# A change to a kernel

A Trainium2 kernel in raw Bass. Each change is traced through the code before it is run; then its result is given, and at the end why.

## The inputs

From the reference program:

~~~python
kernel_name = 'mk_audio_tower_d1_tok_audfeat768_r4_405c2b'
~~~

The reference program's inputs, by name, type and shape:

~~~text
x: float32 [4, 1024, 192]
L0_tok_w_dw: float32 [192, 1, 7]
L0_tok_b_dw: float32 [192]
L0_tok_w_pw: float32 [192, 192, 1]
L0_tok_b_pw: float32 [192]
L0_tok_gamma: float32 [192]
L0_tok_beta: float32 [192]
L0_attn_Wq: float32 [192, 192]
L0_attn_Wk: float32 [192, 192]
L0_attn_Wv: float32 [192, 192]
L0_attn_Wo: float32 [192, 192]
L0_ffn_Wg: float32 [192, 8]
L0_ffn_bg: float32 [8]
L0_ffn_W1: float32 [8, 192, 768]
L0_ffn_b1: float32 [8, 768]
L0_ffn_W2: float32 [8, 768, 192]
L0_ffn_b2: float32 [8, 192]
L0_ffn_Wv: float32 [192]
L0_ffn_bv: float32 []
L0_ffn_Wm: float32 [192]
L0_ffn_bm: float32 []
L0_ffn_Wo: float32 [2, 192]
L0_ffn_bo: float32 [192]
L0_ffn_bk_scale: float32 []
~~~

## The kernel

This version passes the check below. Parts that the changes do not touch are left out, as marked.

~~~python
from contextlib import ExitStack
import concourse.bass as bass
from concourse import mybir
P = 128
F32 = mybir.dt.float32
I32 = mybir.dt.int32
BF16 = mybir.dt.bfloat16
ALU = mybir.AluOpType
ACT = mybir.ActivationFunctionType
# ... lines 10 to 15 stand in the diff
NT = N // P
TT = B * NT
NC = D // 2 + 1
NS = D // 2 - 1
NF = NT // 2
QT = N // 4
HEADS, HD = 12, 16
QUAD = 32
HG = HEADS // 4
# ... lines 25 to 27 left out
Q_PART = ((0,), (1,), (2,), (0, 1))
K_PART = ((0, 1), (0, 1), (0, 1), (2,))
# ... lines 30 to 39 stand in the diff
SLOT_TILES = TT + E - 1
EARLY = TT - NT
SURE = -(-(EARLY * P - E * (P - 1)) // P)
PASSES = (slice(0, EARLY), slice(EARLY, TT))
KEEP = int(N * (1.0 - 0.6))
LCH = 32
CH = N // LCH
GR = 4
SL = LCH // GR
LEVELS = CH.bit_length() - 1
# ... lines 50 to 57 left out
class Steps:
    def __init__(self, eng, sem):
        self.eng, self.sem, self.count = eng, sem, 0
    def mark(self, ins):
        ins.then_inc(self.sem, 1)
        self.count += 1
        return ins
    def settle(self, but=0):
        self.eng.wait_ge(self.sem, self.count - but)
    def then(self, ins):
        self.mark(ins)
        self.settle()
# ... lines 70 to 72 left out
def build(nc, t):
    with ExitStack() as ctx:
        def sb(name, shape, dt=F32):
            return ctx.enter_context(nc.sbuf_tensor(name, shape, dt))
        def sem(name):
            return ctx.enter_context(nc.semaphore(name))
        ring = [ctx.enter_context(nc.psum_tensor(f"ring{i}", [P, 2, 512], F32)) for i in range(2)]
        att_all = ctx.enter_context(nc.psum_tensor("att", [P, HG, 512], F32))
        att = [att_all[:, i, :] for i in range(HG)]
        misc = ctx.enter_context(nc.psum_tensor("misc", [P, 512], F32))
        def squares(u):
            j, heads = UNITS[u]
            return (prob if len(heads) == 2 else prob4)[:, u % 4, :, 0:N - P * j]
# ... lines 86 to 95 stand in the diff
        wk = sb("wk", [DC, 2, D])
        wv = sb("wv", [DC, 2, D])
        wo = sb("wo", [DC, 2, D])
        ident = sb("ident", [P, P])
# ... lines 100 to 102 left out
        pref = sb("pref", [P, HG * HC4])
# ... lines 104 to 110 left out
        b1t = sb("b1t", [P, E * HC])
        w2 = sb("w2", [P, E * HC * D])
# ... lines 113 to 127 stand in the diff
        q_stack, k_stack = stacks[:, 0, :, :], stacks[:, 1, :, :]
        idle = sb("idle", [P, 2 * P], BF16)
        wvrow = sb("wvrow", [P, D])
        bvcol = sb("bvcol", [P, 1])
# ... lines 132 to 139 stand in the diff
        xnT = sb("xnT", [DC + 1, 2, N])
        x2T = sb("x2T", [DC + 1, 2, N])
# ... lines 142 to 144 left out
        q_parts, k_parts = ([area[0:DC, i * N:i * N + N].bitcast(BF16).rearrange("p (c n) -> p c n", c=2)
                             for i in range(PARTS)] for area in (q_area, k_area))
# ... lines 147 to 153 stand in the diff
        attended = probs[:, 0:NT * D].rearrange("p (a h d) -> p a h d", a=2, d=HD)
        att_tok = probs[:, 0:NT * D].rearrange("p (t d) -> p t d", d=D)
        att_T = probs[0:DC, S:S + 2 * N].rearrange("p (c n) -> p c n", c=2)
        projected = att_all[:, 0:2, 0:2 * D].rearrange("p a (i d) -> p a i d", i=2)
        oT = sb("oT", [P, HG, N])
# ... lines 159 to 165 left out
        nz = sb("nz", [P, NT])
# ... lines 167 to 185 left out
        at = 2 * 2 * P
# ... lines 187 to 227 left out
        unit = [scan_tab[:, LEVELS * P + 16 * i:LEVELS * P + 16 * i + 16] for i in range(LEVELS)]
# ... lines 229 to 241 left out
        s_x = sem("x_loaded")
# ... lines 243 to 247 left out
        zeroed, idle_zeroed = sem("buffers_zeroed"), sem("idle_operand_zeroed")
        conv_done = sem("conv_done")
        taps_ready, tap_sums_done, tap_sums_copied = sem("taps_ready"), sem("tap_sums_done"), sem("tap_sums_copied")
        pw_done = sem("pointwise_done")
        pool_done = sem("pooled_done")
        col_done = sem("channel_dft_done")
        gh_zeroed, gh_copied = sem("gh_zeroed"), sem("gh_copied")
        row_done = sem("token_dft_done")
        a_copied = sem("cosine_part_copied")
        y_done = sem("y_done")
# ... lines 258 to 263 left out
        xt_done = sem("xn_transposed")
# ... lines 265 to 272 left out
        av_done = sem("weights_used")
# ... lines 274 to 276 left out
        back_done, back_copied = sem("attention_turned_back"), sem("attention_turned_back_copied")
# ... lines 278 to 280 left out
        dve_step, pool_step, act_step = sem("dve_step"), sem("pool_step"), sem("act_step")
# ... lines 282 to 313 left out
        CONV = [(wdw, "w_dw"), (vec2, "vec2"), (ident, "ident")]
        FRONT = [(wpw, "w_pw"), (dft_c, "dft_c"), (cos_n, "cos_n"), (sin_n, "sin_n")]
# ... lines 316 to 320 left out
        TILE_PAIRS = (SLOT_TILES - 1) // 2
        LAST_PAIR = TILE_PAIRS - 1
# ... lines 323 to 330 stand in the diff
            front(1)
            attend(0)
# ... lines 333 to 339 left out
        def store_out(eng, odd):
            for i in range(2):
                for b in range(odd, B, 2):
                    eng.wait_ge(out_ready, B * i + b + 1)
                    first = NT * b + 2 * i
                    eng.dma_start(t["out"][P * first:P * first + 2 * P, :].rearrange("(n p) d -> p n d", p=P),
                                  h_all[:, first:first + 2, :]).then_inc(s_out, 16)
        @block.sync
        def _(sp):
            def load(dst, name, s):
# ... lines 350 to 358 stand in the diff
            for dst, name in ATTN:
                load(dst, name, s_wa)
# ... lines 361 to 364 left out
            def project(b):
                def store_parts(dram_, parts, ready, out):
                    for i in range(PARTS):
# ... lines 368 to 370 left out
                        for o in range(2):
                            sp.dma_start(dram_[i, :, 6 * o:6 * o + 6, :].rearrange("d h n -> d (h n)"),
                                         parts[i][:, o, :]).then_inc(out, 16)
# ... lines 374 to 376 left out
                if b > 0:
                    sp.wait_ge(s_done, NU * b)
                def load_rows(dst, dram_, parts):
                    if len(parts) == 1:
                        src = dram_[parts[0]].rearrange("d h n -> d (h n)")[:, None, :].to_broadcast(
                            [HD, 2, HEADS * N])
                    else:
                        src = dram_[0:2].rearrange("i d h n -> d i (h n)")
                    sp.dma_start(dst.rearrange("p h n -> p (h n)"), src).then_inc(s_stack, 16)
# ... lines 386 to 400 left out
            sp.wait_ge(row_done, B)
            sp.wait_ge(conv_done, 2 * B)
            sp.wait_ge(s_stack, 16 * STACK_LOADS * B)
            sp.dma_start(w2[:], t["w2"]).then_inc(s_w2, 16)
            sp.wait_ge(s_done, NU * B)
            sp.dma_start(w1b, t["w1b"]).then_inc(s_w1b, 16)
            sp.wait_ge(wo_done, B)
            sp.dma_start(b2, t["b2"].to_broadcast([P, E * D])).then_inc(s_w2, 16)
            sp.wait_ge(xt_done, 2 * B)
# ... lines 410 to 413 left out
            def load_meta(part, first, last):
                sp.dma_start(meta[:, first:last, :], xs_dram[P * first:P * last, D:ROW].rearrange(
                    "(t p) k -> p t k", p=P)).then_inc(s_meta[part], 16)
# ... lines 417 to 429 left out
            sp.wait_ge(conv_done, 2 * B)
            sp.wait_ge(pw_done, 2 * B)
            sp.dma_start(wide[:], sc_dram[None, :].to_broadcast([P, B * N])).then_inc(s_sc_in, 16)
# ... lines 433 to 456 left out
        @block.gpsimd
# ... lines 458 to 467 stand in the diff
            def project(b):
                pass
            def attend(b):
                for n in range(NU):
                    pool.wait_ge(sq_done, NU * b + n + 1)
                    diag = squares(n)[:, :, 0:P]
                    nc.gpsimd.affine_select(diag, diag, [[0, len(UNITS[n][1])], [1, P]], ALU.is_ge, minus_one,
# ... lines 475 to 477 left out
            for n, tiles in enumerate(PASSES):
# ... lines 479 to 492 left out
                store_slots(i, i % 2)
# ... lines 494 to 513 stand in the diff
                        turned(done)
                if b == 0:
                    act.wait_ge(s_wa, 16 * len(ATTN))
                for n in range(NU):
                    j, heads = UNITS[n]
                    act.wait_ge(s_done, NU * b + n + 1)
                    if n == 0 and b > 0:
                        act.wait_ge(wo_done, b)
                    if n >= 4 or b > 0:
                        act.wait_ge(av_done, NU * b + n - 3)
                    bank = (ring if len(heads) == 2 else ring4)[n % 2]
                    nc.scalar.activation(squares(n), bank[:, :, 0:N - P * j], ACT.Square,
                                         bias=ones[:, 0:1], scale=0.25).then_inc(sq_done, 1)
                    if b == B - 1 and n == 3:
# ... lines 528 to 534 stand in the diff
            def turned_back(b):
                act.wait_ge(back_done, b + 1)
# ... lines 537 to 544 stand in the diff
                    act.wait_ge(xt_done, 2 * b + c + 1)
                    nc.scalar.activation(xnT[0:DC, c, :], ring[0][0:DC, c, :], ACT.Copy).then_inc(xt_copied, 1)
                if b > 0:
                    sums(b - 1)
                for s, part, ready1, ready2, rest_ready, r, out in (
# ... lines 550 to 554 left out
                    nc.scalar.activation(part[0][:], ring[r][0:DC, :, :], ACT.Copy).then_inc(ready1, 1)
                    act.wait_ge(rest_ready, b + 1)
                    nc.scalar.activation(part[1][:], rest, ACT.Copy).then_inc(ready2, 1)
                act.wait_ge(v_done, b + 1)
                if b == 0:
                    act.wait_ge(zeroed, 2)
                else:
                    act.wait_ge(av_done, NU * b)
                nc.scalar.activation(va[:, :, :, 0:HD],
                                     ring4[1][:, :, 0:D].rearrange("p t (h d) -> p t h d", d=HD),
                                     ACT.Copy).then_inc(v_copied, 1)
# ... lines 566 to 568 left out
                nc.scalar.activation(pref[0:NT, :], misc[0:NT, 2 * P:2 * P + HG * HC4], ACT.Copy
                                     ).then_inc(pre_copied, 1)
# ... lines 571 to 583 stand in the diff
            def turned(b):
# ... lines 585 to 589 left out
                nc.scalar.activation((xnT, x2T)[b % 2][0:DC, :, :], turn_bank(b)[0:DC, :, :],
                                     ACT.Copy).then_inc(t2_copied, 1)
# ... lines 592 to 595 left out
            def copy_slots(i, slot):
                act.wait_ge(xst_done, i + 1)
                ahead(act, up_done, i - 1)
                nc.scalar.activation(xsT[slot][:], att[slot][:, 0:2 * P].rearrange("p (c n) -> p c n", c=2),
                                     ACT.Copy).then_inc(xst_copied, 1)
# ... lines 601 to 624 left out
        @block.vector
# ... lines 626 to 652 stand in the diff
                st.settle()
                for i in range(NT):
                    st.mark(nc.vector.bn_aggr(mv[:, i, :], stats[:, i, :]))
                st.settle()
# ... lines 657 to 659 left out
                for _ in range(RSQRT_ROUNDS):
                    st.then(nc.vector.tensor_tensor(nz[:], ny[:], ny[:], ALU.mult))
                    st.then(nc.vector.scalar_tensor_tensor(nz[:], nz[:], -0.5, nx[:], ALU.mult, ALU.mult))
                    st.then(nc.vector.scalar_tensor_tensor(ny[:], nz[:], 1.5, ny[:], ALU.add, ALU.mult))
                for i in range(NT):
                    st.mark(nc.vector.tensor_scalar(dst(i), src(i), mv[:, i, 0:1], ny[:, i:i + 1],
# ... lines 666 to 697 stand in the diff
                    dve.wait_ge(s_wa, 16 * len(ATTN))
                else:
                    dve.wait_ge(xt_done, 2 * b)
                hb = h_all[:, NT * b:NT * b + NT, :]
                g3 = gamma[:, None, :].to_broadcast([P, NT, D])
                b3 = beta[:, None, :].to_broadcast([P, NT, D])
                st.then(nc.vector.tensor_tensor(hb, y[:], g3, ALU.mult))
                st.then(nc.vector.tensor_tensor(hb, hb, b3, ALU.add))
                layernorm(lambda i: h_all[:, NT * b + i, :], lambda i: xn[:, i, :])
                nc.vector.tensor_copy(nz[:, 0:1], xn[:, 0, 0:1]).then_inc(xn_ready, 1)
            def front(b):
                pool(b)
# ... lines 710 to 715 stand in the diff
                if b == 0:
# ... lines 717 to 719 left out
            def project(b):
                for src, part, ready1, rest_ready, ready2, ready3 in (
                        (ring[1], q_parts, q1_ready, q_rest, q2_ready, q3_ready),
                        (ring[0], k_parts, k1_ready, k_rest, k2_ready, k3_ready)):
                    dve.wait_ge(ready1, b + 1)
                    nc.vector.tensor_tensor(rest, src[0:DC, :, :], part[0][:], ALU.subtract
# ... lines 726 to 728 left out
                    nc.vector.tensor_tensor(part[2][:], rest, part[1][:], ALU.subtract).then_inc(ready3, 1)
                    dve.wait_ge(ready3, b + 1)
                if b > 0:
# ... lines 732 to 739 stand in the diff
                    choose(0)
                    place(0)
            def normalise_again(b):
                layernorm(lambda i: h_all[:, NT * b + i, :], lambda i: x2_all[:, NT * b + i, 0:D])
                nc.vector.tensor_copy(nz[:, 0:1], x2_all[:, NT * b, 0:1]).then_inc(x2_ready, 1)
            def divide(b):
                for a in range(2):
                    dve.wait_ge(tok_done, 2 * b + a + 1)
                    st.then(nc.vector.reciprocal(rden[:, a, :], by_token[:, a, :, HD]))
                    nc.vector.tensor_tensor(attended[:, a, :, :], by_token[:, a, :, 0:HD],
                                            rden[:, a, :, None].to_broadcast([P, 2 * HEADS, HD]), ALU.mult
                                            ).then_inc(o_ready, 1)
            def add_attended(b):
                dve.wait_ge(wo_done, b + 1)
                hb = h_all[:, NT * b:NT * b + NT, :].rearrange("p (a i) d -> p a i d", a=2)
                st.then(nc.vector.tensor_tensor(hb, hb, projected, ALU.add))
                nc.vector.tensor_copy(nz[:, 0:1], h_all[:, NT * b, 0:1]).then_inc(attn_added, 1)
# ... lines 757 to 760 left out
            def choose(n):
# ... lines 762 to 771 left out
                V.tensor_tensor(ex[:, tiles, :], le, over(mx), ALU.subtract).then_inc(nd_ready, 1)
# ... lines 773 to 776 left out
            def place(n):
# ... lines 778 to 789 left out
                first = tile_of(excl)[:, :, 0]
# ... lines 791 to 833 left out
                if n == 0:
# ... lines 835 to 843 left out
                    st.then(V.tensor_scalar(over_8, tidx[:], eight[0:1, 0:1], None, ALU.subtract))
# ... lines 845 to 849 left out
                else:
                    st.then(V.tensor_tensor(passed, at_tile(over_8), after[0:1, None, :].to_broadcast(
                        [1, SLOT_TILES + 1, E]), ALU.is_ge))
                    st.then(V.tensor_reduce(te_all, passed, AX, ALU.add))
# ... lines 854 to 870 stand in the diff
                e = dve.value_load(te_i[0:1, bass.ds(i, 1)], min_val=0, max_val=E - 1)
# ... lines 872 to 876 left out
            def count_higher(i):
                b = i // NT
                if i > 1:
                    st.settle(but=1)
# ... lines 881 to 900 left out
            def spread(i):
                part = i - IN_DRAM
# ... lines 903 to 951 left out
            half = B * CH
# ... lines 953 to 959 left out
            for l in range(SL):
                new, one, two = qq[:, l + 2, :, :, :], qq[:, l + 1, :, :, :], qq[:, l, :, :, :]
# ... lines 962 to 967 left out
            for k in range(2):
                src = qq[:, SL + 1 - k, :, :, :]
# ... lines 970 to 1059 left out
        def _(pe):
            def keep_clock(n, bank=att[2]):
                for _ in range(n):
# ... lines 1063 to 1101 stand in the diff
                        nc.tensor.matmul(cosine, cos_n[:, i, P * k:P * k + P], gh[:, i, 0:NC],
                                         start=(i == 0), stop=False)
                    nc.tensor.matmul(cosine, sin_n[:, 0, P * k:P * k + P], gh[:, 0, D:D + NC],
                                     start=False, stop=True)
                    for i in range(NF):
                        last = nc.tensor.matmul(sine, sin_n[:, i, P * k:P * k + P], gh[:, i, NC:D],
                                                start=(i == 0), stop=(i == NF - 1))
                last.then_inc(row_done, 1)
            def project(b):
                pe.wait_ge(xn_ready, b + 1)
                if b > 0:
                    pe.wait_ge(sq_done, NU * b)
                for c in range(2):
# ... lines 1115 to 1117 left out
                    last.then_inc(xt_done, 1)
# ... lines 1119 to 1131 left out
                for i in range(NT):
                    for c in range(2):
                        last = nc.tensor.matmul(ring4[1][:, i, 0:D], xnT[0:DC, c, P * i:P * i + P],
# ... lines 1135 to 1139 left out
                else:
                    keep_clock(8, misc)
                pe.wait_ge(v_copied, b + 1)
                for j in range(NT):
# ... lines 1144 to 1150 stand in the diff
                pe.wait_ge(ot_copied, HG * (b + 1))
                for i in range(NT):
                    at = HG * HC4 * (i % 2)
                    nc.tensor.matmul(att[i // 2][:, at:at + HG * HC4], sel[:, i, :], pref[:], start=True, stop=False)
                    for g in range(HG):
                        last = nc.tensor.matmul(att[i // 2][:, at + HC4 * g:at + HC4 * g + HC4],
                                                oT[:, g, P * i:P * i + P], pick[:], start=False,
                                                stop=(g == HG - 1))
# ... lines 1159 to 1168 left out
            def output(b):
                pe.wait_ge(back_copied, b + 1)
                for i in range(NT):
                    for c in range(2):
                        last = nc.tensor.matmul(projected[:, i // 2, i % 2, :], att_T[:, c, P * i:P * i + P],
                                                wo[:, c, :], start=(c == 0), stop=(c == 1))
                last.then_inc(wo_done, 1)
            def attend(b):
                pe.wait_ge(s_stack, 16 * STACK_LOADS * (b + 1))
                def scores(n):
# ... lines 1179 to 1186 stand in the diff
                        last = nc.tensor.matmul(bank[:, at, 0:N - P * j],
                                                k_stack[:, h, P * j:P * j + P], q_stack[:, h, P * j:N],
                                                start=True, stop=True)
                    last.then_inc(s_done, 1)
                def values(n):
                    j, heads = UNITS[n]
                    if n == 0 and b > 0:
                        pe.wait_ge(attn_added, b)
                    pe.wait_ge(p_ready, NU * b + n + 1)
                    for at, h in enumerate(heads):
# ... lines 1197 to 1216 stand in the diff
                    pe.wait_ge(t2_copied, b - 1)
                for c in range(2):
                    for i in range(NT):
                        last = nc.tensor.transpose(turn_bank(b)[0:DC, c, P * i:P * i + P],
                                                   x2_all[:, NT * b + i, DC * c:DC * c + DC], ident[:])
# ... lines 1222 to 1228 left out
            def logits(b):
                for i in range(NT):
                    at = 16 * (NT * b + i)
                    for c in range(2):
                        last = nc.tensor.matmul(misc[:, at:at + E + 1],
# ... lines 1234 to 1270 stand in the diff
                    pe.wait_ge(ones_rows, 2)
                    turn(0)
# ... lines 1273 to 1281 left out
            pe.wait_ge(sq_done, NU * B)
# ... lines 1283 to 1290 left out
            def turn_slots(i, slot, loads):
# ... lines 1292 to 1294 left out
                nc.tensor.transpose(att[slot][:, P:2 * P], xs[slot][:, P:2 * P], ident[:]).then_inc(xst_done, 1)
# ... lines 1296 to 1342 left out
            nc.tensor.transpose(misc[0:TT, 2 * P:3 * P], score[:], ident[:]).then_inc(st_done, 1)
# ... lines 1344 to 1355 left out
            nc.tensor.transpose(misc[0:TT, 384:384 + P], mask[:], ident[:]).then_inc(mt_done, 1)
# ... lines 1357 to 1364 left out
            for i in range(LEVELS):
                at = (att[0], misc)[i % 2][:, 16 * i:16 * i + 16]
# ... lines 1367 to 1386 left out
            for i in range(2):
                for b in range(B):
                    rows = slice(QUAD * b, QUAD * b + QUAD)
# ... lines 1390 to 1392 left out
def layouts(inp, np):
    a = {k: np.asarray(v) for k, v in inp.items()}
# ... lines 1395 to 1404 stand in the diff
        return w.T.reshape(D, 2, PAIRS, HD).transpose(0, 1, 3, 2).reshape(D, D)
    o["wq"] = chunked(by_dim(a["L0_attn_Wq"]))
    o["wk"] = chunked(by_dim(a["L0_attn_Wk"]))
    o["wv"] = chunked(a["L0_attn_Wv"].T)
    o["wo"] = chunked(a["L0_attn_Wo"].T)
# ... lines 1410 to 1422 stand in the diff
    o["pick"] = (p[:, None] == QUAD * (np.arange(HC4) // HR)[None, :] + (np.arange(HC4) % HR)[None, :]).astype(f)
    o["sel"] = np.broadcast_to(((p[:, None] == np.arange(NT)[None, :]) | (p[:, None] == NT))[:, :, None],
                               (P, NT, P)).astype(f)
    o["pref"] = np.zeros((P, HG * HC4), f)
    o["pref"][NT, HD::HR] = EPS_ATTN
    o["steps"] = np.broadcast_to((np.arange(NT)[None, :] >= np.arange(NT)[:, None]).astype(f), (P, NT, NT)).copy()
    o["ones"] = np.ones((P, P), f)
    o["rev"] = np.broadcast_to(np.arange(E, 0, -1).astype(f), (P, E)).copy()
    o["thr"] = np.broadcast_to((P * np.arange(TT)).astype(f), (P, TT)).copy()
    o["tidx"] = np.arange(SLOT_TILES + 1).astype(f)[None, :]
# ... lines 1433 to 1483 left out
~~~

## The check

Each version is built for the chip and then run in the instruction-level simulator with its race detector on. The run must end, and the outputs must be finite and agree with the reference within bounds. A version can fail by a data race, a semaphore race, a deadlock, NaN or inf, wrong values, a read of memory that it has not written, or a refusal by the build. The simulator fills memory that was never written with NaN and refuses most reads of bytes that still belong to an earlier tile.

## Change 1, to the kernel above

~~~diff
--- before.py
+++ after.py
@@ -10,6 +10,7 @@
 AX = mybir.AxisListType.X
 B, S, D = 4, 1024, 192
 DC = D // 2
+DL = D - 128
 TAPS = 7
 HALO = TAPS // 2
 N = S // 2
@@ -30,10 +31,14 @@
 FOUR = len(Q_PART)
 STACK_LOADS = 2 * FOUR
 PAIRS = HEADS // 2
-UNITS = ([(j, tuple(range(2 * i, 2 * i + 2))) for j in range(2) for i in range(PAIRS)]
-         + [(j, tuple(range(4 * g, 4 * g + 4))) for j in range(2, NT) for g in range(HG)])
+def pair_units(j, g):
+    return [(j, tuple(range(4 * g + 2 * i, 4 * g + 2 * i + 2))) for i in range(2)]
+GROUPS = [pair_units(0, g) for g in range(HG)]
+for g in range(HG):
+    GROUPS += [[(j, tuple(range(4 * g, 4 * g + 4)))] for j in (3, 2)] + [pair_units(1, g)]
+UNITS = [unit for group in GROUPS for unit in group]
 NU = len(UNITS)
-FIRST_QUAD = 2 * PAIRS
+LAST_OF_HEADS = [max(n for n, (j, heads) in enumerate(UNITS) if heads[0] // 4 == g) for g in range(HG)]
 E, HID = 8, 768
 HC = HID // P
 UPS = HC // 2
@@ -86,10 +91,10 @@
         def turn_bank(b):
             return ring[b % 2]
         ring4 = [r[:, :, :].rearrange("p a (b n) -> p (a b) n", b=2) for r in ring]
-        wdw = sb("wdw", [DC, 2, TAPS])
-        vec2 = sb("vec2", [DC, 2, 2])
-        wpw = sb("wpw", [DC, 2, D])
-        dft_c = sb("dft_c", [DC, 2, D])
+        wdw = sb("wdw", [P, 2, TAPS])
+        vec2 = sb("vec2", [P, 2, 2])
+        wpw = sb("wpw", [P, 2, D])
+        dft_c = sb("dft_c", [P, 2, D])
         gamma = sb("gamma", [P, D])
         beta = sb("beta", [P, D])
         wq = sb("wq", [DC, 2, D])
@@ -113,15 +118,19 @@
         cos_n = w2[:, 0:NF * N].rearrange("p (i n) -> p i n", n=N)
         sin_n = w2[:, NF * N:2 * NF * N].rearrange("p (i n) -> p i n", n=N)
         at = 2 * NF * N
-        xin = w2[0:DC, at:at + 2 * (S + 2 * HALO)].rearrange("p (c n) -> p c n", c=2)
+        xin = w2[:, at:at + 2 * (S + 2 * HALO)].rearrange("p (c n) -> p c n", c=2)
         at += 2 * (S + 2 * HALO)
-        even = w2[0:DC, at:at + N].rearrange("p (c n) -> p c n", c=2)
-        odd = w2[0:DC, at + N:at + 2 * N].rearrange("p (c n) -> p c n", c=2)
-        at += 2 * N
+        even, odd = (w2[:, at + 2 * P * i:at + 2 * P * i + 2 * P].rearrange("p (h n) -> p h n", h=2) for i in range(2))
+        at += 4 * P
+        even_s, odd_s = (w2[:, at + P * i:at + P * i + P] for i in range(2))
+        at += 2 * P
         assert at <= E * HC * D
-        def outer_inner(ap, half):
-            quarters = ap.rearrange("p (q n) -> p q n", q=4)
-            return quarters[:, 1:3, :] if half else quarters[:, 0::3, :]
+        def of_parity(ap, h):
+            return ap.rearrange("p (n four) -> p n four", four=4)[:, :, 2 * h:2 * h + 2]
+        def in_pairs(ap):
+            return ap.rearrange("p (n two) -> p n two", two=2)
+        def rows_of(h):
+            return slice(DL * h, DL * h + DL)
         w1b_area = sb("w1b", [P, E * HID])
         w1b = w1b_area[:, 0:E * HID // 2]
         stacks = w1b_area[:].bitcast(BF16).rearrange("p (s h n) -> p s h n", s=2, h=HEADS)
@@ -132,8 +141,10 @@
         scale3 = sb("scale3", [P, 1])
         onecol = sb("onecol", [P, 1])
         wide = sb("wide", [P, 2 * S])
-        conv = wide[0:DC, :].rearrange("p (c n) -> p c n", c=2)
-        pooled = sb("pooled", [DC, 2, N + 1])
+        conv = wide[:, 0:S].rearrange("p (h n) -> p h n", h=2)
+        conv_s = wide[:, S:S + N]
+        pooled = sb("pooled", [P, 2, N // 2 + 1])
+        pooled_s = sb("pooled_s", [P, N // 2 + 1])
         gh = sb("gh", [P, NF, D + NC])
         y = sb("y", [P, NT, D])
         xn = sb("xn", [P, NT, D])
@@ -147,7 +158,7 @@
         rest = x2T[0:DC, :, :]
         va = sb("va", [P, NT, HEADS, QUAD])
         probs = sb("probs", [P, 4 * 2 * N])
-        taps = probs[0:DC, 0:TAPS * DC].rearrange("p (k c) -> p k c", k=TAPS)
+        taps = probs[:, 0:TAPS * P].rearrange("p (k c) -> p k c", k=TAPS)
         prob = probs[:].rearrange("p (a h n) -> p a h n", a=4, h=2)
         prob4 = probs[:].rearrange("p (a h n) -> p a h n", a=4, h=4)
         by_token = att_all[:, 0:2, 0:2 * HG * HC4].rearrange("p a (h d) -> p a h d", d=HR)
@@ -323,8 +334,8 @@
         assert SLOT_TILES % 2 == 1
         IN_DRAM = SLOT_TILES - 2
         assert SURE == 5 and SURE % 2 == 1
-        WARM_START, WARM_CONV = 26, 22
-        WARM_PROJECT, WARM_EXPERTS, WARM_FEATURES, WARM_ROWS = 8, 32, 14, 10
+        WARM_START, WARM_CONV, WARM_FOLD = 26, 26, 20
+        WARM_PROJECT, WARM_EXPERTS, WARM_FEATURES, WARM_ROWS = 56, 32, 14, 10
         def order(front, project, attend):
             front(0)
             project(0)
@@ -350,9 +361,12 @@
                 sp.dma_start(dst if isinstance(dst, bass.AP) else dst[:], t[name]).then_inc(s, 16)
             def load_x(b):
                 if b > 0:
-                    sp.wait_ge(tap_sums_done, 1 if b == 1 else 3)
+                    sp.wait_ge(tap_sums_done, min(b, 2))
                     sp.wait_ge(conv_done, 2 * b)
-                sp.dma_start(xin[:, :, HALO:HALO + S], t["x"][b]).then_inc(s_x, 16)
+                sp.dma_start(xin[:, 0, HALO:HALO + S], t["x"][b, 0:P, :]).then_inc(s_x, 16)
+                for h in range(2):
+                    first = HALO - 2 * h
+                    sp.dma_start(xin[rows_of(h), 1, first:first + S], t["x"][b, P:D, :]).then_inc(s_x, 16)
             load_x(0)
             for dst, name in FRONT:
                 load(dst, name, s_wf)
@@ -458,10 +472,11 @@
         def _(pool):
             minus_one = pool.to_reg(-1.0)
             nc.gpsimd.memset(idle[:], 0.0).then_inc(idle_zeroed, 1)
-            nc.gpsimd.memset(xin[:, :, 0:HALO], 0.0).then_inc(pool_step, 1)
+            nc.gpsimd.memset(xin[:, :, 0:HALO - 2], 0.0).then_inc(pool_step, 1)
+            nc.gpsimd.memset(xin[:, 0, HALO - 2:HALO], 0.0).then_inc(pool_step, 1)
             nc.gpsimd.memset(xin[:, :, HALO + S:], 0.0).then_inc(zeroed, 1)
             nc.gpsimd.memset(va[:], 0.0).then_inc(pool_step, 1)
-            pool.wait_ge(pool_step, 2)
+            pool.wait_ge(pool_step, 3)
             nc.gpsimd.memset(va[:, :, :, HD:HD + 1], 1.0).then_inc(zeroed, 1)
             def front(b):
                 pass
@@ -494,20 +509,20 @@
         @block.scalar
         def _(act):
             def front(b):
-                for i in range(NF):
-                    act.wait_ge(col_done, 2 * b + i + 1)
-                    if b > 0:
-                        act.wait_ge(row_done, b)
-                    if b == 0 and i == 0:
-                        act.wait_ge(gh_zeroed, 1)
-                    if i == 1:
-                        nc.scalar.activation(gh[0:1, 0, D:D + NC], ring[0][0:1, i, 2 * P:2 * P + NC], ACT.Copy
-                                             ).then_inc(gh_copied, 1)
-                    nc.scalar.activation(gh[:, i, 0:D], ring[0][:, i, 0:D], ACT.Copy).then_inc(gh_copied, 1)
+                act.wait_ge(col_done, 2 * b + 1)
+                if b > 0:
+                    act.wait_ge(row_done, b)
+                else:
+                    act.wait_ge(gh_zeroed, 1)
+                nc.scalar.activation(gh[0:1, 0, D:D + NC], ring[1][0:1, 1, 0:NC], ACT.Copy).then_inc(gh_copied, 1)
+                act.wait_ge(col_done, 2 * b + 2)
+                nc.scalar.activation(gh[:, :, 0:D], ring[0][:, :, 0:D], ACT.Copy).then_inc(gh_copied, 1)
                 act.wait_ge(row_done, b + 1)
                 if b > 0:
                     act.wait_ge(xn_ready, b)
-                nc.scalar.activation(y[:, :, 0:NC], ring4[1][:, :, NS:D], ACT.Copy).then_inc(a_copied, 1)
+                    act.wait_ge(xt_done, 2 * b)
+                nc.scalar.activation(y[:, 0:2, 0:NC], ring4[1][:, 0:2, NS:D], ACT.Copy).then_inc(a_copied, 1)
+                nc.scalar.activation(xn[:, 0:2, 0:NS], ring4[1][:, 0:2, 0:NS], ACT.Copy).then_inc(a_copied, 1)
             def attend(b):
                 if b == B - 1:
                     for done in range(B - 1):
@@ -528,7 +543,7 @@
                         exponents(0)
             def sums(b):
                 for g in range(HG):
-                    act.wait_ge(av_done, NU * b + NU - HG + g + 1)
+                    act.wait_ge(av_done, NU * b + LAST_OF_HEADS[g] + 1)
                     if g == 0 and b > 0:
                         act.wait_ge(tok_done, 2 * b)
                     nc.scalar.activation(oT[:, g, :], att[g], ACT.Copy).then_inc(ot_copied, 1)
@@ -537,8 +552,7 @@
                 nc.scalar.activation(att_T, ring[0][0:DC, :, :], ACT.Copy).then_inc(back_copied, 1)
             def project(b):
                 if b == 0:
-                    copy_taps(1, 0)
-                    copy_taps(2, 1)
+                    copy_taps(1)
                 if b > 0:
                     act.wait_ge(v_done, b)
                 for c in range(2):
@@ -571,13 +585,12 @@
             for dst, name in CONV:
                 act.dma_start(dst[:], t[name]).then_inc(s_wc, 16)
             act.wait_ge(s_wc, 16 * len(CONV))
-            nc.scalar.activation(gh[0:DC, 0, 0:TAPS], wdw[:, 0, :], ACT.Identity, bias=vec2[:, 0, 1:2]
+            nc.scalar.activation(gh[:, 0, 0:TAPS], wdw[:, 0, :], ACT.Identity, bias=vec2[:, 0, 1:2]
                                  ).then_inc(act_step, 1)
-            def copy_taps(n, half):
+            def copy_taps(n):
                 act.wait_ge(tap_sums_done, n + 1)
-                nc.scalar.activation(outer_inner(conv[:, 1, :], half), att[half][0:DC, :].rearrange(
-                    "p (q n) -> p q n", q=2), ACT.Identity, bias=vec2[:, 0, 1:2]).then_inc(tap_sums_copied, 1)
-            copy_taps(0, 1)
+                nc.scalar.activation(conv_s, att[n], ACT.Identity, bias=vec2[:, 0, 1:2]).then_inc(tap_sums_copied, 1)
+            copy_taps(0)
             def exponents(n):
                 act.wait_ge(nd_ready, n + 1)
                 nc.scalar.activation(ex[:, PASSES[n], :], ex[:, PASSES[n], :], ACT.Exp).then_inc(ex_ready, 1)
@@ -626,27 +639,28 @@
         def _(dve):
             st = Steps(dve, dve_step)
             def convolve(b, halves=(0, 1)):
-                dve.wait_ge(s_x, 16 * (b + 1))
+                dve.wait_ge(s_x, 48 * (b + 1))
                 if b == 0:
                     dve.wait_ge(s_wc, 16 * len(CONV))
                 if b > 0:
                     dve.wait_ge(pw_done, 2 * b)
-                for half in halves:
-                    chunks = 1 if b == 1 or (b == 0 and half == 1) else 2
-                    for tap in range(TAPS):
-                        for c in range(chunks):
-                            src = outer_inner(xin[:, c, tap:tap + S], half)
-                            dst = outer_inner(conv[:, c, :], half)
-                            w = wdw[:, c, tap:tap + 1]
-                            if tap == 0:
-                                ins = nc.vector.tensor_scalar(dst, src, w, vec2[:, 0, c:c + 1],
-                                                              ALU.mult, ALU.add)
-                            else:
-                                st.settle(but=chunks - 1)
-                                ins = nc.vector.scalar_tensor_tensor(dst, src, w, dst, ALU.mult, ALU.add)
-                            st.mark(ins)
-                    st.settle()
-                    nc.vector.tensor_scalar(nz[:, 0:1], nz[:, 0:1], 1.0, None, ALU.mult).then_inc(conv_done, 1)
+                long = lambda h: (xin[:, 0, :], conv[:, h, :], h, 0)
+                chains = [long(h) for h in halves]
+                if b >= 2 and 0 in halves:
+                    chains.append((xin[:, 1, :], conv_s, 0, 1))
+                for tap in range(TAPS):
+                    for src, dst, h, c in chains:
+                        dst = in_pairs(dst)
+                        src = of_parity(src[:, tap:tap + S], h)
+                        w = wdw[:, c, tap:tap + 1]
+                        if tap == 0:
+                            ins = nc.vector.tensor_scalar(dst, src, w, vec2[:, 0, c:c + 1], ALU.mult, ALU.add)
+                        else:
+                            st.settle(but=len(chains) - 1)
+                            ins = nc.vector.scalar_tensor_tensor(dst, src, w, dst, ALU.mult, ALU.add)
+                        st.mark(ins)
+                st.settle()
+                nc.vector.tensor_scalar(nz[:, 0:1], nz[:, 0:1], 1.0, None, ALU.mult).then_inc(conv_done, len(halves))
             def layernorm(src, dst):
                 for i in range(NT):
                     st.mark(nc.vector.bn_stats(stats[:, i, :], src(i)))
@@ -666,32 +680,37 @@
                                                     ALU.subtract, ALU.mult))
                 st.settle()
             def pool(b):
-                for half in range(2):
-                    dve.wait_ge(pw_done, 2 * b + half + 1)
-                    if b > 0:
-                        dve.wait_ge(col_done, 2 * b)
-                    for o in range(2):
-                        pairs = ring[o][0:DC, half, :].rearrange("p (q n two) -> p q n two", q=2, two=2)
-                        st.mark(nc.vector.tensor_reduce(outer_inner(pooled[:, o, 0:N], half), pairs, AX, ALU.max))
-                    for o in range(2):
-                        st.settle(but=1 - o)
-                        part = outer_inner(pooled[:, o, 0:N], half)
-                        st.mark(nc.vector.tensor_scalar(part, part, vec2[:, 1, o:o + 1], 0.0, ALU.add, ALU.max))
-                    st.settle()
-                    if b > 0:
-                        dve.wait_ge(col_done, 2 * b)
-                    near, far = pooled[:, :, QT * half:QT * half + QT], pooled[:, :, N - QT * half:N - QT * half - QT:-1]
-                    nc.vector.tensor_tensor(even[:, :, QT * half:QT * half + QT], near, far, ALU.add
-                                            ).then_inc(pool_done, 1)
-                    skip = 1 - half
-                    nc.vector.tensor_tensor(odd[:, :, QT * half + skip:QT * half + QT], near[:, :, skip:],
-                                            far[:, :, skip:], ALU.subtract).then_inc(pool_done, 1)
+                V = nc.vector
+                even_n = N // 2
+                def gather(into, bank, c):
+                    st.then(V.tensor_reduce(into, bank, AX, ALU.max))
+                    st.then(V.tensor_scalar(into, into, vec2[:, 1, c:c + 1], 0.0, ALU.add, ALU.max))
+                def fold(of, low, high, h):
+                    near, far = of[:, 0:P], of[:, even_n - h:even_n - h - P:-1]
+                    V.tensor_tensor(low, near, far, ALU.add).then_inc(pool_done, 1)
+                    V.tensor_tensor(high[:, 1 - h:], near[:, 1 - h:], far[:, 1 - h:], ALU.subtract).then_inc(pool_done, 1)
+                dve.wait_ge(pw_done, 2 * b + 1)
+                if b > 0:
+                    dve.wait_ge(col_done, 2 * b)
+                gather(pooled[:, :, 0:even_n], ring[0][:, :, :].rearrange("p h (n two) -> p h n two", two=2), 0)
+                for h in range(2):
+                    fold(pooled[:, h, :], even[:, h, :], odd[:, h, :], h)
+                dve.wait_ge(pw_done, 2 * b + 2)
+                gather(pooled_s[:, 0:even_n], in_pairs(ring[1][:, 0, :]), 1)
+                for h in range(2):
+                    fold(pooled_s[rows_of(h), :], even_s[rows_of(h), :], odd_s[rows_of(h), :], h)
             def untangle(b):
-                dve.wait_ge(a_copied, b + 1)
-                sine = ring4[1][:, :, 0:NS]
+                dve.wait_ge(row_done, b + 1)
+                if b > 0:
+                    dve.wait_ge(xt_done, 2 * b)
+                st.mark(nc.vector.tensor_copy(y[:, 2:4, 0:NC], ring4[1][:, 2:4, NS:D]))
+                nc.vector.tensor_copy(xn[:, 2:4, 0:NS], ring4[1][:, 2:4, 0:NS]).then_inc(y_done, 1)
+                st.settle()
+                dve.wait_ge(y_done, b + 1)
+                dve.wait_ge(a_copied, 2 * (b + 1))
+                sine = xn[:, :, 0:NS]
                 st.then(nc.vector.tensor_tensor(y[:, :, D - 1:NC - 1:-1], y[:, :, 1:NC - 1], sine, ALU.add))
                 st.then(nc.vector.tensor_tensor(y[:, :, 1:NC - 1], y[:, :, 1:NC - 1], sine, ALU.subtract))
-                nc.vector.tensor_copy(nz[:, 0:1], y[:, 0, 0:1]).then_inc(y_done, 1)
             def normalise(b):
                 layernorm(lambda i: y[:, i, :], lambda i: y[:, i, :])
                 if b == 0:
@@ -710,6 +729,7 @@
                 if b == 0:
                     convolve(1, (0,))
                 if b >= 2:
+                    add_attended(b - 2)
                     normalise_again(b - 2)
                 untangle(b)
                 normalise(b)
@@ -732,8 +752,8 @@
                     divide(b - 1)
                     if b < B - 1:
                         convolve(b + 1, (1,))
+                if b == B - 1:
                     add_attended(b - 1)
-                if b == B - 1:
                     normalise_again(b - 1)
             def attend(b):
                 if b == B - 1:
@@ -854,17 +874,22 @@
                     st.then(V.tensor_tensor(te_all, te_all, te_known, ALU.add))
                     V.tensor_scalar(te_i[:, SURE:], te_all[:, SURE:], float(E - 1), None, ALU.min).then_inc(te_ready, 1)
             st.then(nc.vector.memset(nz[:], 0.0))
-            st.mark(nc.vector.memset(pooled[:, :, N:N + 1], 0.0))
-            st.mark(nc.vector.memset(odd[:, :, 0:1], 0.0))
+            st.mark(nc.vector.memset(pooled[:, 0, N // 2:], 0.0))
+            st.mark(nc.vector.memset(pooled_s[:, N // 2:], 0.0))
+            st.mark(nc.vector.memset(xin[rows_of(0), 1, HALO - 2:HALO], 0.0))
+            st.mark(nc.vector.memset(xin[rows_of(1), 1, HALO - 2 + S:HALO + S], 0.0))
+            st.mark(nc.vector.memset(odd[:, 0, 0:1], 0.0))
+            st.mark(nc.vector.memset(odd_s[rows_of(0), 0:1], 0.0))
             nc.vector.memset(gh[:, 0, D:D + NC], 0.0).then_inc(gh_zeroed, 1)
             for m in (xnT, x2T):
                 nc.vector.memset(m[DC:DC + 1, :, :], 1.0).then_inc(ones_rows, 1)
             dve.wait_ge(s_wc, 16 * len(CONV))
-            nc.vector.tensor_tensor(taps, ident[0:DC, None, 0:DC].to_broadcast([DC, TAPS, DC]),
-                                    wdw[:, 1, :, None].to_broadcast([DC, TAPS, DC]), ALU.mult
+            st.settle()
+            nc.vector.tensor_tensor(taps, ident[:, None, :].to_broadcast([P, TAPS, P]),
+                                    wdw[:, 1, :, None].to_broadcast([P, TAPS, P]), ALU.mult
                                     ).then_inc(taps_ready, 1)
             dve.wait_ge(zeroed, 1)
-            dve.wait_ge(pool_step, 1)
+            dve.wait_ge(pool_step, 2)
             convolve(0)
             order(front, project, attend)
             def fetch_w1(i, slot):
@@ -1063,39 +1088,46 @@
                     nc.tensor.matmul(bank[:, 0:2 * P], idle[:, 0:P], idle[:], start=True, stop=True)
             def pointwise(b):
                 if b > 0:
-                    pe.wait_ge(gh_copied, 3 * b)
+                    pe.wait_ge(gh_copied, 2 * b)
+                    pe.wait_ge(back_copied, b - 1)
                     pe.wait_ge(y_done, b)
+                    pe.wait_ge(a_copied, 2 * b)
                 if b == 1:
                     pe.wait_ge(k_rest, 1)
                     pe.wait_ge(v_copied, 1)
-                for half in range(2):
-                    if b == 0 and half == 1:
-                        keep_clock(8)
-                        pe.wait_ge(tap_sums_copied, 1)
-                    if b == 1:
-                        pe.wait_ge(tap_sums_copied, 2 + half)
-                    pe.wait_ge(conv_done, 2 * b + half + 1)
-                    for o in range(2):
-                        for c in range(2):
-                            last = nc.tensor.matmul(ring[o][0:DC, half, :], wpw[:, c, DC * o:DC * o + DC],
-                                                    outer_inner(conv[:, c, :], half),
-                                                    start=(c == 0), stop=(c == 1))
-                    last.then_inc(pw_done, 1)
+                pe.wait_ge(conv_done, 2 * b + 1)
+                for h in range(2):
+                    pe.wait_ge(conv_done, 2 * b + 1 + h)
+                    nc.tensor.matmul(ring[0][:, h, :], wpw[:, 0, 0:P], conv[:, h, :], start=True, stop=False)
+                if b < 2:
+                    pe.wait_ge(tap_sums_copied, b + 1)
+                for h in range(2):
+                    last = nc.tensor.matmul(ring[0][:, h, :], wpw[rows_of(h), 1, 0:P], conv_s[rows_of(h), :],
+                                            start=False, stop=True)
+                last.then_inc(pw_done, 1)
+                for h in range(2):
+                    nc.tensor.matmul(ring[1][rows_of(h), 0, :], wpw[:, 0, P:D], conv[:, h, :], start=True, stop=False)
+                for h in range(2):
+                    last = nc.tensor.matmul(ring[1][rows_of(h), 0, :], wpw[rows_of(h), 1, P:D], conv_s[rows_of(h), :],
+                                            start=False, stop=True)
+                last.then_inc(pw_done, 1)
             def transform(b):
+                middle = ring[1][:, 1, 0:NC]
+                parts = ((even, even_s, slice(0, NC)), (odd, odd_s, slice(NC, D)))
+                pe.wait_ge(pool_done, 8 * b + 4)
                 for i in range(NF):
-                    if i == 1:
-                        keep_clock(13)
-                    pe.wait_ge(pool_done, 2 * (NF * b + i + 1))
-                    for src, dst in ((even, slice(0, NC)), (odd, slice(NC, D))):
-                        for c in range(2):
-                            last = nc.tensor.matmul(ring[0][:, i, dst], src[:, c, P * i:P * i + P],
-                                                    dft_c[:, c, dst], start=(c == 0), stop=(c == 1))
-                    if i == 1:
-                        for c in range(2):
-                            last = nc.tensor.matmul(ring[0][:, i, 2 * P:2 * P + NC], pooled[:, c, N // 2:N // 2 + P],
-                                                    dft_c[:, c, 0:NC], start=(c == 0), stop=(c == 1))
-                    last.then_inc(col_done, 1)
-                pe.wait_ge(gh_copied, 3 * b + 3)
+                    for src, _, dst in parts:
+                        nc.tensor.matmul(ring[0][:, i, dst], src[:, i, :], dft_c[:, 0, dst], start=(dst.start == 0), stop=False)
+                nc.tensor.matmul(middle, pooled[:, 0, P:2 * P], dft_c[:, 0, 0:NC], start=True, stop=False)
+                pe.wait_ge(pool_done, 8 * b + 8)
+                nc.tensor.matmul(middle, pooled_s[rows_of(0), P:2 * P], dft_c[rows_of(0), 1, 0:NC], start=False, stop=True
+                                 ).then_inc(col_done, 1)
+                for _, src, dst in parts:
+                    for i in range(NF):
+                        last = nc.tensor.matmul(ring[0][:, i, dst], src[rows_of(i), :], dft_c[rows_of(i), 1, dst],
+                                                start=False, stop=(dst.start > 0))
+                last.then_inc(col_done, 1)
+                pe.wait_ge(gh_copied, 2 * b + 2)
                 for k in range(NT):
                     cosine, sine = ring4[1][:, k, NS:D], ring4[1][:, k, 0:NS]
                     for i in range(NF):
@@ -1144,7 +1176,7 @@
                     last = nc.tensor.matmul(misc[0:NT, 2 * P:2 * P + HG * HC4], steps[:, j, :],
                                             va[:, j, :, 0:HR], start=(j == 0), stop=(j == NT - 1))
                 last.then_inc(pre_done, 1)
-                if b > 0:
+                if b == B - 1:
                     output(b - 1)
             def turn_attended(b):
                 pe.wait_ge(pre_copied, b + 1)
@@ -1179,8 +1211,8 @@
                     j, heads = UNITS[n]
                     bank = (ring if len(heads) == 2 else ring4)[n % 2]
                     if n == 1 and b < B - 1:
-                        keep_clock(12)
                         pe.wait_ge(y_done, b + 2)
+                        pe.wait_ge(a_copied, 2 * (b + 2))
                     if n >= 2:
                         pe.wait_ge(sq_done, NU * b + n - 1)
                     for at, h in enumerate(heads):
@@ -1197,20 +1229,18 @@
                         g, q = divmod(h, 4)
                         last = nc.tensor.matmul(att[g][QUAD * q:QUAD * q + QUAD, P * j:N],
                                                 va[:, j, h, :], squares(n)[:, at, :],
-                                                start=(j == 0), stop=(j == NT - 1))
+                                                start=(j == 0), stop=(j == 1))
                     last.then_inc(av_done, 1)
-                for n in range(NU):
-                    scores(n)
+                first = [sum(len(group) for group in GROUPS[:i]) for i in range(len(GROUPS) + 1)]
+                for n in range(NU + 2):
+                    if n < NU:
+                        scores(n)
                     if b == B - 1 and n == 4:
                         count(0)
-                    if n <= FIRST_QUAD + 1:
-                        if n % 2 and n >= 3:
-                            values(n - 3)
-                            values(n - 2)
-                    else:
-                        values(n - 2)
-                values(NU - 2)
-                values(NU - 1)
+                    for i in range(len(GROUPS)):
+                        if first[i + 1] - 1 == n - 2:
+                            for u in range(first[i], first[i + 1]):
+                                values(u)
             def turn(b):
                 pe.wait_ge(x2_ready, b + 1)
                 if b >= 2:
@@ -1234,37 +1264,38 @@
                                                 (xnT, x2T)[b % 2][0:DC + c, c, P * i:P * i + P],
                                                 wgm[0:DC + c, c, :], start=(c == 0), stop=(c == 1))
                 last.then_inc(lg_done, 1)
-            def sum_taps(half):
-                xq = [outer_inner(xin[:, 1, tap:tap + S], half) for tap in range(TAPS)]
+            def sum_taps(b):
                 for tap in range(TAPS):
-                    last = nc.tensor.matmul(att[half][0:DC, :], taps[:, tap, :], xq[tap],
+                    last = nc.tensor.matmul(att[b], taps[:, tap, :], of_parity(xin[:, 1, tap:tap + S], 0),
                                             start=(tap == 0), stop=(tap == TAPS - 1))
                 last.then_inc(tap_sums_done, 1)
             pe.wait_ge(idle_zeroed, 1)
             keep_clock(WARM_START)
-            pe.wait_ge(s_x, 16)
+            pe.wait_ge(s_x, 48)
             pe.wait_ge(zeroed, 1)
+            pe.wait_ge(pool_step, 2)
             pe.wait_ge(taps_ready, 1)
-            sum_taps(1)
+            sum_taps(0)
             keep_clock(WARM_CONV)
             pe.wait_ge(s_wf, 16 * len(FRONT))
             pointwise(0)
+            keep_clock(WARM_FOLD)
             transform(0)
-            pe.wait_ge(s_x, 16 * 2)
-            pe.wait_ge(tap_sums_copied, 1)
-            sum_taps(0)
+            pe.wait_ge(s_x, 96)
             sum_taps(1)
             pe.wait_ge(y_done, 1)
             keep_clock(WARM_PROJECT)
             pe.wait_ge(s_wa, 16 * len(ATTN))
             project(0)
             pointwise(1)
+            keep_clock(WARM_FOLD)
             transform(1)
             attend(0)
             project(1)
             for b in range(1, B):
                 if b + 1 < B:
                     pointwise(b + 1)
+                    output(b - 1)
                     transform(b + 1)
                 if b + 1 == B:
                     pe.wait_ge(s_wm, 16 * len(MOE))
@@ -1395,10 +1426,12 @@
     def chunked(w):
         return np.ascontiguousarray(w.reshape(2, DC, -1).transpose(1, 0, 2))
     o = {}
-    o["x"] = np.ascontiguousarray(a["x"].reshape(B, S, 2, DC).transpose(0, 3, 2, 1))
-    o["w_dw"] = chunked(a["L0_tok_w_dw"][:, 0, :])
-    o["vec2"] = np.ascontiguousarray(np.stack([a["L0_tok_b_dw"].reshape(2, DC).T, a["L0_tok_b_pw"].reshape(2, DC).T], 1))
-    o["w_pw"] = chunked(a["L0_tok_w_pw"][:, :, 0].T)
+    def long_short(w):
+        return np.ascontiguousarray(np.stack([w[:P], np.concatenate([w[P:], w[P:]])], 1))
+    o["x"] = np.ascontiguousarray(a["x"].transpose(0, 2, 1))
+    o["w_dw"] = long_short(a["L0_tok_w_dw"][:, 0, :])
+    o["vec2"] = np.ascontiguousarray(np.stack([long_short(a["L0_tok_b_dw"]), long_short(a["L0_tok_b_pw"])], 1))
+    o["w_pw"] = long_short(a["L0_tok_w_pw"][:, :, 0].T)
     o["gamma"] = np.ascontiguousarray(np.broadcast_to(a["L0_tok_gamma"], (P, D)))
     o["beta"] = np.ascontiguousarray(np.broadcast_to(a["L0_tok_beta"], (P, D)))
     def by_dim(w):
@@ -1410,13 +1443,13 @@
     f = np.float32
     n = np.arange(N)
     ang = 2 * np.pi * ((n[:, None] * n[None, :]) % N) / N
-    by_tile = lambda table: np.ascontiguousarray(table[:N // 2].astype(f).reshape(NF, P, N).transpose(1, 0, 2))
+    by_tile = lambda table: np.ascontiguousarray(table[:N // 2].astype(f).reshape(P, NF, N))
     sine = np.sin(ang)
     sine[0] = 1 - 2 * (n % 2)
     o["cos_n"], o["sin_n"] = by_tile(np.cos(ang)), by_tile(sine)
     d = np.arange(D)
     ang = 2 * np.pi * ((d[:, None] * d[None, :]) % D) / D
-    o["dft_c"] = chunked(np.concatenate([np.cos(ang[:, :NC]), np.sin(ang[:, 1:NC - 1])], 1).astype(f))
+    o["dft_c"] = long_short(np.concatenate([np.cos(ang[:, :NC]), np.sin(ang[:, 1:NC - 1])], 1).astype(f))
     p = np.arange(P)
     o["ident"] = np.eye(P, dtype=f)
     o["tri_strict"] = (p[:, None] < p[None, :]).astype(f)
~~~

### Trace

1. The diff, in order.
- Constants: `DL`=64; `UNITS` reordered by `GROUPS`; `LAST_OF_HEADS`.
- Operands `wdw`, `vec2`, `wpw`, `dft_c` go to 128 partitions.
- `w2` views: `xin`, `even`, `odd`, `even_s`, `odd_s`. Then `conv`, `conv_s` in `wide`; `pooled`, `pooled_s`; `taps` in `probs`.
- SP: three x loads per batch on `s_x`. Pool: halo memsets on `pool_step`.
- ACT: `front`, `sums`, `copy_taps`. DVE: `convolve`, `pool`, `untangle`, a later `add_attended`, extra memsets.
- PE: `pointwise`, `transform`, a later `output`, `values` order, `sum_taps`. Host layouts.

2. Space. In `w2`: 2048 + 2060 = 4108, + 512 = 4620, + 256 = 4876, under 8·6·192 = 9216. `pooled` falls from 1026 to 514 floats per partition and `pooled_s` adds 257, so SBUF shrinks. `taps` takes 896 of 4096 floats.

3. Are the halos written before being read? Short taps read columns tap+4n and tap+4n+1, at most 6+1020+1 = 1027. Rows 0..63 hold x in columns 3..1026, rows 64..127 in 1..1024. Pool zeroes column 0 of both chunks, columns 1..2 of chunk 0, and 1027..1029. DVE zeroes `xin[rows_of(0), 1, 1:3]` and `xin[rows_of(1), 1, 1025:1027]`. Every column read is covered. PE waits `zeroed` 1, `pool_step` 2 and `taps_ready` 1, the last issued after `st.settle()`. Column tap+4n on the upper rows is x index (4n+2)+tap−3, which is parity 1.

4. `s_x`: three DMAs give 48 per batch; DVE waits `48 * (b + 1)`, PE 48 and 96. DMAs share the semaphore, but each wait is for the full total, and `load_x(1)` follows `tap_sums_done` 1 and `conv_done` 2, both after 48. Partial counts cannot satisfy it, as the Trainium skill's DMA page requires. `load_x(2)` waits `tap_sums_done` 2 and `conv_done` 4; batches 2 and 3 use DVE for the short chunk in half 0, so `conv_done` covers it.

5. `conv_done`: `convolve(0)` adds 2 at once, later halves 1 each. PE's waits for 1 and 2 are met together, after both chains settle. With c chains, `settle(but=c-1)` leaves only instructions of the other chains open. An increment of 2 on a compute instruction departs from the usual 1; `then_inc` takes a value, and no printed line refuses it. A small doubt remains.

6. Can `conv_s` be overwritten early? `copy_taps(1)` waits `tap_sums_done` 2; that matmul follows `pointwise(0)` on PE, and the Trainium skill's TensorE page gives matmul completion in program order. `convolve(2, ...)` waits `pw_done` 4, after `pointwise(1)` waited `tap_sums_copied` 2. `copy_taps` reads `att[0]` and `att[1]`, while `keep_clock` writes `att[2]`. Closed.

7. `pointwise` groups. `ring[0][:, h, :]` is bank h: the K=128 matmul starts it, K=64 rows 64h add to it. `ring[1][rows_of(h), 0, :]` is one bank, quadrants 0–1 then 2–3; each start clears only its quadrants. Do the two K=64 matmuls collide? They are different row tiles in one bank, but also different column tiles. The PSUM page reports the measured collision for one bank and quadrant, although the quoted AWS sentence forbids row tiles by bank. The quadrants are disjoint here; it is the main residual risk.

8. `transform`. In bank i, `even` starts columns 0:97, clearing the whole bank; `odd` with `start=False` finds clear bits and overwrites 97:192. The short parts then add from row tile i into bank i only, so the short parts of two row tiles never share one of these banks. `stop` falls on the odd matmuls, last in each bank. `middle` is bank 1 of `ring[1]`, while DVE reduces bank 0. `pool_done` gains 2 per fold, four folds, so 8b+4 and 8b+8 fit.

9. Folding arithmetic. `pooled[:, h, n]` is token 2n+h. The mirror is 256−n for h=0 (slice 256 down to 129, where 256 is the zeroed pad) and 255−n for h=1 (255 down to 128). `odd[:, 0, 0]` and `odd_s` rows 0..63 column 0 are zeroed once. `middle` row 0 is token 256, n=128. The host table `reshape(P, NF, N)` puts row 2p+i at partition p, tile i. They agree.

10. `gh`: two increments per batch; waits 2b and 2b+2 match. The middle copy waits `col_done` 2b+1, the wide copy 2b+2. For b=0, `gh_zeroed` precedes. Row matmuls overwrite `ring[1]` only after `gh_copied` 2b+2 and `pool_done` 8b+8.

11. `untangle`. ACT copies tiles 0..1 (bank 0), DVE tiles 2..3 (bank 1): no bank shared. Both wait `xt_done` 2b before writing `xn`, and ACT also `xn_ready` b before `y`. DVE then waits `y_done`, its own step and `a_copied` 2(b+1). Sine width is 95 on both sides: 191..97 and 1..95. `y_done` now fires earlier, so are all readers guarded? `pointwise` waits `y_done` b and `a_copied` 2b; `attend` n=1 waits b+2 and 2(b+2); `project` goes through `xn_ready`. Closed.

12. Unit order. Group sizes are 2,2,2 then (1,1,2) three times: 18, as before. For each g, j=0 starts all 512 columns of the head's quadrant, then 3, 2, and j=1 with `stop`. Last indices are 9, 13, 17, used by `sums`. Could slots deadlock? `scores(n)` needs square n−2, which needs values of n−6; a pair's first unit is issued after `scores(u+3)`, so unit n−6 is issued by n−3. The tail `range(NU + 2)` issues unit 17 at n=19.

13. Delayed `output`. First trip, after `project(1)`: `pointwise(2)`, `output(0)`, `transform(2)`, `attend(1)`. `ring[0]` still holds the turned-back data; `pe.wait_ge(back_copied, b - 1)` gives 1 in `pointwise(2)`. `att_T` in `probs` survives since ACT's first square waits `wo_done` b. `projected` survives since `values(0)` waits `attn_added` b. DVE `add_attended(0)` sits in `front(2)` after `pool(2)`, which needs only `pointwise(2)`; no cycle. `project(3)` keeps `output(2)` and `add_attended(2)`. The call sites of `convolve(b+1, (0,))` and the last `output` are left out; the printed counts fit them.

14. Host tables: `vec2` indexes kind then chunk, `w_pw` and `dft_c` split 128 plus 64 duplicated. These match every operand's rows.

15. No fault was met. The riskiest new access is the short-channel pair into bank 0 of `ring[1]` from two row tiles; `ring[1][rows_of(h), 0, :]` keeps the quadrants disjoint. The forecast is a pass, with residual doubt on that bank and on the increment of 2.

Verdict before the run: it passes the check (chance of passing: 79 in 100).

### Result

The version passed the check.

## Why change 1 passed

A near version failed with a data race:

~~~text
RaceCondition: Serialization hazard (Pool instruction with Q7 core 4 writing SBUF partitions 64-79 then Pool instruction with Q7 core 0 writing SBUF partitions 64-79): the earlier instruction is Pool instruction #5 and engine Pool is only synchronized with Pool instructions through #4 when the current instruction issues; two Q7 cores both reading, or both writing, the same 16 SBUF partitions at the same time can corrupt data and hang the Pool engine (seen on trn2 hardware). Make the Pool engine wait for the earlier instruction's completion before it issues the current one.
Earlier instruction:
[cut]
~~~

From that version to this one (the hunks that bear on the fault; one other is left out):

~~~diff
--- before.py
+++ after.py
@@ -473,12 +473,9 @@
             minus_one = pool.to_reg(-1.0)
             nc.gpsimd.memset(idle[:], 0.0).then_inc(idle_zeroed, 1)
-            nc.gpsimd.memset(xin[rows_of(0), :, 0:HALO], 0.0).then_inc(pool_step, 1)
-            nc.gpsimd.memset(xin[rows_of(0), :, HALO + S:], 0.0).then_inc(pool_step, 1)
-            nc.gpsimd.memset(xin[rows_of(1), 0, 0:HALO], 0.0).then_inc(pool_step, 1)
-            nc.gpsimd.memset(xin[rows_of(1), 0, HALO + S:], 0.0).then_inc(pool_step, 1)
-            nc.gpsimd.memset(xin[rows_of(1), 1, 0:HALO - 2], 0.0).then_inc(pool_step, 1)
-            nc.gpsimd.memset(xin[rows_of(1), 1, HALO - 2 + S:], 0.0).then_inc(zeroed, 1)
+            nc.gpsimd.memset(xin[:, :, 0:HALO - 2], 0.0).then_inc(pool_step, 1)
+            nc.gpsimd.memset(xin[:, 0, HALO - 2:HALO], 0.0).then_inc(pool_step, 1)
+            nc.gpsimd.memset(xin[:, :, HALO + S:], 0.0).then_inc(zeroed, 1)
             nc.gpsimd.memset(va[:], 0.0).then_inc(pool_step, 1)
-            pool.wait_ge(pool_step, 6)
+            pool.wait_ge(pool_step, 3)
             nc.gpsimd.memset(va[:, :, :, HD:HD + 1], 1.0).then_inc(zeroed, 1)
             def front(b):
@@ -880,4 +877,6 @@
             st.mark(nc.vector.memset(pooled[:, 0, N // 2:], 0.0))
             st.mark(nc.vector.memset(pooled_s[:, N // 2:], 0.0))
+            st.mark(nc.vector.memset(xin[rows_of(0), 1, HALO - 2:HALO], 0.0))
+            st.mark(nc.vector.memset(xin[rows_of(1), 1, HALO - 2 + S:HALO + S], 0.0))
             st.mark(nc.vector.memset(odd[:, 0, 0:1], 0.0))
             st.mark(nc.vector.memset(odd_s[rows_of(0), 0:1], 0.0))
@@ -886,9 +885,10 @@
                 nc.vector.memset(m[DC:DC + 1, :, :], 1.0).then_inc(ones_rows, 1)
             dve.wait_ge(s_wc, 16 * len(CONV))
+            st.settle()
             nc.vector.tensor_tensor(taps, ident[:, None, :].to_broadcast([P, TAPS, P]),
                                     wdw[:, 1, :, None].to_broadcast([P, TAPS, P]), ALU.mult
                                     ).then_inc(taps_ready, 1)
             dve.wait_ge(zeroed, 1)
-            dve.wait_ge(pool_step, 5)
+            dve.wait_ge(pool_step, 2)
             convolve(0)
             order(front, project, attend)
@@ -1273,5 +1274,5 @@
             pe.wait_ge(s_x, 48)
             pe.wait_ge(zeroed, 1)
-            pe.wait_ge(pool_step, 5)
+            pe.wait_ge(pool_step, 2)
             pe.wait_ge(taps_ready, 1)
             sum_taps(0)
~~~

The easiest place to break was the Pool memsets of the `xin` halos, because the two 64-row halves need different zero columns. Here each printed start-up Pool memset covers all 128 partitions from partition 0: `idle[:]`, `nc.gpsimd.memset(xin[:, :, 0:HALO - 2], 0.0)`, then `xin[:, 0, HALO - 2:HALO]`, `xin[:, :, HALO + S:]`, `va[:]` and `va[:, :, :, HD:HD + 1]`. Core 4 therefore writes partitions 64-79 in every one of them, and no second core does.

The near version used `xin[rows_of(1), 0, 0:HALO]`, which starts at partition 64. Q7 cores are counted from the operand's start partition, so core 0 writes 64-79 there. The message has core 4 first, then core 0. The earlier memset is likely `idle[:]`, the only full-width one issued before the `rows_of(1)` memsets, with no Pool wait between. The message supplies the rule: two cores writing the same 16 partitions need a wait for the earlier instruction's completion.

The strips that differ by half moved to DVE: `xin[rows_of(0), 1, HALO - 2:HALO]` and `xin[rows_of(1), 1, HALO - 2 + S:HALO + S]`. The `st.settle()` before `taps_ready` orders them ahead of the readers, and the `pool_step` waits of DVE and PE became 2 for the two remaining counted `xin` memsets, while Pool's own wait became 3 because it also counts `va[:]`.

The trace in hindsight. The forecast was right. Step 3 comes nearest: its column coverage is correct (maximum short-tap column 1027, strips 1..2 and 1025..1026), and it cites the settle before `taps_ready`. It never asks which Q7 core writes which partitions, so the risk shown by the near version was missed.

Step 13 is false where it says `pool(2)`, "which needs only `pointwise(2)`". It also has `dve.wait_ge(col_done, 2 * b)`, here 4, which `transform(1)` supplies earlier; the no-cycle conclusion stands. That step's call of `attend(1)` and the calls of `convolve(b+1, (0,))` after the first rest on left-out lines.

The pass settles that the build and simulator accept step 5's increment of 2. Step 7's two row tiles in one bank, in disjoint quadrants, passed the simulator; on a chip this is not run.

To carry over. When a buffer is split into partition halves, check each Pool instruction's start partition against its unwaited Pool neighbours: a start at 64 after a full-width write puts core 0 on the partitions that core 4 wrote.
